# A change to a kernel

A Trainium2 kernel in Tile for eight cores. Each change is traced through the code before it is run; then its result is given, and at the end why.

## The inputs

From the reference program:

~~~python
kernel_name = 'mk_xattn_seq_d2_seqx_r2_c9be3d'
~~~

The reference program's inputs, by name, type and shape, before any split over the cores:

~~~text
x: bfloat16 [8, 100, 512]
ctx_1024: bfloat16 [8, 722, 512]
L0_xattn_wq: bfloat16 [512, 512]
L0_xattn_bq: bfloat16 [512]
L0_xattn_wk: bfloat16 [512, 512]
L0_xattn_bk: bfloat16 [512]
L0_xattn_wv: bfloat16 [512, 512]
L0_xattn_bv: bfloat16 [512]
L0_xattn_wo: bfloat16 [512, 512]
L0_xattn_bo: bfloat16 [512]
L0_xattn_ln1_g: bfloat16 [512]
L0_xattn_ln1_b: bfloat16 [512]
L0_xattn_ln2_g: bfloat16 [512]
L0_xattn_ln2_b: bfloat16 [512]
L0_xattn_w1: bfloat16 [512, 2048]
L0_xattn_b1: bfloat16 [2048]
L0_xattn_w2: bfloat16 [2048, 512]
L0_xattn_b2: bfloat16 [512]
L1_xattn_Wq: bfloat16 [512, 1024]
L1_xattn_Wk: bfloat16 [512, 1024]
L1_xattn_Wv: bfloat16 [512, 1024]
L1_xattn_Wfc: bfloat16 [1024, 512]
L1_xattn_gamma: bfloat16 [512]
L1_xattn_beta: bfloat16 [512]
~~~

## The kernel

This version passes the check below.

~~~python
from concourse import mybir
from concourse.libnrt import PhysicalAddress, get_dma_mask_from_physical, logical_to_physical_core_id
BF = mybir.dt.bfloat16
F32 = mybir.dt.float32
ACT = mybir.ActivationFunctionType
OP = mybir.AluOpType
AX = mybir.AxisListType
ENG = mybir.EngineType
SQ, SK, E = 100, 722, 512
SKP = 768
KT = 6
KN = [128] * 5 + [82]
TABLE = "natural_log_exp_and_others"
def input_shard_spec():
    b = ("core_a", "core_b", "hbm")
    return {"x": (b, None, None), "ctx_1024": (b, None, None)}
def kernel(tc, ins, outs):
    nc = tc.nc
    from contextlib import ExitStack
    from itertools import chain
    with ExitStack() as es:
        cst = es.enter_context(tc.sbuf_pool(name="cst", bufs=1))
        wk_ = es.enter_context(tc.sbuf_pool(name="work", bufs=3))
        pools = {}
        def psum(wide, narrow):
            if pools:
                pools["stack"].close()
            st = pools["stack"] = es.enter_context(ExitStack())
            pools["p1"] = st.enter_context(tc.psum_pool(name=f"p{wide}{len(names)}", bufs=wide, reuse_waits="tile"))
            pools["s"] = st.enter_context(tc.psum_pool(name=f"s{wide}{len(names)}", bufs=narrow, reuse_waits="tile"))
            names.append(wide)
        names = []
        es.enter_context(tc.manual_schedule(engines={ENG.PE, ENG.Activation, ENG.DVE, ENG.SP}))
        psum(2, 4)
        def T(shape, dt, name):
            return cst.tile(shape, dt, name=name)
        def P1T():
            return pools["p1"].tile([128, 2, 512], F32, name="p1")
        def S(shape=(128, 512), dt=F32):
            return pools["s"].tile(list(shape), dt, name="s")
        craw = T([128, KT, E], BF, "craw")
        xs = T([128, E], BF, "xs")
        ctx = ins["ctx_1024"]
        nc.sync.dma_start(out=craw[:, 0, :], in_=ctx[0, 0:128, :])
        nc.scalar.dma_start(out=craw[:, 1, :], in_=ctx[0, 128:256, :])
        nc.scalar.dma_start(out=craw[:, 2, :], in_=ctx[0, 256:384, :])
        nc.scalar.dma_start(out=craw[:, 3:5, :], in_=ctx[0, 384:640, :].rearrange("(t p) d -> p t d", p=128))
        def wtile(key, kt, n):
            return T([128, kt, n], BF, "w_" + key), ins[key][:, :].rearrange("(k p) n -> p k n", p=128)
        wk, wk_d = wtile("L0_xattn_wk", 4, 512)
        wq, wq_d = wtile("L0_xattn_wq", 4, 512)
        wv, wv_d = wtile("L0_xattn_wv", 4, 512)
        wo, wo_d = wtile("L0_xattn_wo", 4, 512)
        w1, w1_d = wtile("L0_xattn_w1", 4, 2048)
        w2, w2_d = wtile("L0_xattn_w2", 16, 512)
        Wk = [T([128, 4, 512], BF, f"Wk{i}") for i in range(2)]
        Wk_d = ins["L1_xattn_Wk"][:, :].rearrange("(k p) n -> p k n", p=128)
        Wq, Wq_d = wtile("L1_xattn_Wq", 4, 1024)
        Wv, Wv_d = wtile("L1_xattn_Wv", 4, 1024)
        Wf, Wf_d = wtile("L1_xattn_Wfc", 8, 512)
        for i in range(2):
            nc.sync.dma_start(out=Wv[:, 2 * i : 2 * i + 2, 0:512], in_=Wv_d[:, 2 * i : 2 * i + 2, 0:512])
        nc.sync.dma_start(out=craw[:82, 5, :], in_=ctx[0, 640:722, :])
        nc.sync.dma_start(out=xs[:SQ, :], in_=ins["x"][0, :, :])
        nc.sync.dma_start(out=Wk[0][:], in_=Wk_d[:, :, 0:512])
        nc.sync.dma_start(out=wk[:], in_=wk_d)
        nc.sync.dma_start(out=wq[:], in_=wq_d)
        nc.sync.dma_start(out=wv[:], in_=wv_d)
        nc.sync.dma_start(out=Wk[1][:], in_=Wk_d[:, :, 512:1024])
        nc.sync.dma_start(out=Wv[:, :, 512:1024], in_=Wv_d[:, :, 512:1024])
        nc.sync.dma_start(out=wo[:], in_=wo_d)
        for i in range(4):
            nc.sync.dma_start(out=w1[:, :, 512 * i : 512 * i + 512], in_=w1_d[:, :, 512 * i : 512 * i + 512])
        prmA = T([8, 128], BF, "prmA")
        prmC = T([12, 128], BF, "prmC")
        prmB = T([24, 128], BF, "prmB")
        for i, nme in enumerate(["ln1_g", "ln1_b"]):
            nc.scalar.dma_start(out=prmA[4 * i : 4 * i + 4, :], in_=ins["L0_xattn_" + nme][:].rearrange("(a b) -> a b", b=128))
        nc.scalar.preload_act_table_set(TABLE)
        ident = T([128, 128], BF, "ident")
        nc.gpsimd.memset(ident[:], 0.0)
        nc.gpsimd.affine_select(
            out=ident[:], in_=ident[:], compare_op=OP.not_equal, fill=1.0, base=0, pattern=[[-1, 128]], channel_multiplier=1
        )
        ones = T([1, 128], BF, "ones")
        nc.gpsimd.memset(ones[:], 1.0)
        eps_t = {}
        for e in (1e-5, 1e-6):
            t = T([128, 1], F32, "eps%d" % len(eps_t))
            nc.gpsimd.memset(t[:], e)
            eps_t[e] = t
        mv = T([128, KT + 1, 2], F32, "mv")
        nc.gpsimd.memset(mv[:], 1.0)
        for i, nme in enumerate(["bk", "bq", "bv"]):
            nc.gpsimd.dma_start(out=prmC[4 * i : 4 * i + 4, :], in_=ins["L0_xattn_" + nme][:].rearrange("(a b) -> a b", b=128))
        def bload(key):
            t = T([128, E], BF, "b_" + key)
            nc.gpsimd.dma_start(out=t[:], in_=ins[key][:].partition_broadcast(128))
            return t
        for i, (nme, r0, nr) in enumerate([("ln2_g", 0, 4), ("ln2_b", 4, 4), ("b1", 8, 16)]):
            nc.gpsimd.dma_start(out=prmB[r0 : r0 + nr, :], in_=ins["L0_xattn_" + nme][:].rearrange("(a b) -> a b", b=128))
        K0T = T([128, 4, SKP], BF, "K0T")
        QP = 112
        Q0T = T([128, 4, QP], BF, "Q0T")
        V0 = T([128, KT, 16, 33], BF, "V0")
        K1T = T([128, 8, SKP], BF, "K1T")
        V1 = T([128, KT, 16, 65], BF, "V1")
        Q1T = T([128, 8, SQ], BF, "Q1T")
        nc.gpsimd.memset(Q0T[:, :, SQ:QP], 0.0)
        nc.gpsimd.memset(K1T[:, :, SK:SKP], 0.0)
        nc.gpsimd.memset(V0[:, :, :, 32:33], 1.0)
        nc.gpsimd.memset(V1[:, :, :, 64:65], 1.0)
        sel1 = T([128, 128], BF, "sel1")
        nc.gpsimd.memset(sel1[:], 0.0)
        for r in range(2):
            nc.gpsimd.memset(sel1[64 * r : 64 * r + 1, :], 1.0)
        NM = 4
        ms = []
        for i in range(NM):
            m = T([128, 128], BF, f"m{i}")
            nc.gpsimd.memset(m[:], 0.0)
            ms.append(m)
        NP = 4
        pTs = []
        for i in range(NP):
            p = T([128, 2, KT, 128], BF, f"pT{i}")
            nc.gpsimd.memset(p[:, :, :, SQ:128], 0.0)
            pTs.append(p)
        xps = []
        for i in range(3):
            t = T([QP, 2, SKP], BF, f"xp{i}")
            nc.gpsimd.memset(t[:, :, SK:SKP], 0.0)
            xps.append(t)
        rows = T([1, 2, E], BF, "rows")
        nc.gpsimd.dma_start(out=rows[:, 0, :], in_=ins["L0_xattn_bo"][:].unsqueeze(0))
        b2B = bload("L0_xattn_b2")
        gaB = bload("L1_xattn_gamma")
        beB = bload("L1_xattn_beta")
        def rstd_of(out, var, eps):
            nc.scalar.activation(out, var, ACT.Ln, bias=eps_t[eps][: var.shape[0], :])
            nc.scalar.activation(out, out, ACT.Exp, scale=-0.5)
        every = T([128, 8, E], BF, "every")
        nc.gpsimd.memset(every[:SQ], 0.0)
        st = T([128, KT + 1, 6], F32, "st")
        rs = T([128, KT + 1, 1], F32, "rs")
        cn = T([128, KT, E], BF, "cn")
        xn = T([128, E], BF, "xn")
        cT = T([128, 4, SK], BF, "cT")
        nT = T([128, 4, SK], BF, "nT")
        def ln_stats(i, src, n):
            nc.vector.bn_stats(st[:n, i, :], src)
            nc.vector.bn_aggr(mv[:n, i, :], st[:n, i, :])
        def ln_apply(i, dst, src, n):
            nc.vector.tensor_scalar(dst, src, mv[:n, i, 0:1], rs[:n, i, :], OP.subtract, OP.mult)
        HK = [(0, 384), (384, 338)]
        def raw_tr(t):
            n = KN[t]
            ps = S((128, 4, 128), BF)
            for d in range(4):
                nc.tensor.transpose(ps[:, d, :n], craw[:n, t, d * 128 : (d + 1) * 128], ident[:n, :n])
            (nc.vector.tensor_copy if t < 2 else nc.scalar.copy)(cT[:, :, t * 128 : t * 128 + n], ps[:, :, :n])
        def ln_tr(hf, d, eng):
            k0, kw = HK[hf]
            ps = S((128, 384), BF)
            for t in range(3 * hf, 3 * hf + 3):
                n = KN[t]
                nc.tensor.transpose(
                    ps[:, t * 128 - k0 : t * 128 - k0 + n], cn[:n, t, d * 128 : (d + 1) * 128], ident[:n, :n]
                )
            if eng == 0:
                nc.vector.tensor_scalar(nT[:, d, k0 : k0 + kw], ps[:, :kw], G1[:, d : d + 1], B1[:, d : d + 1], OP.mult, OP.add)
            else:
                nc.scalar.activation(
                    nT[:, d, k0 : k0 + kw], ps[:, :kw], ACT.Identity, bias=B1[:, d : d + 1], scale=G1[:, d : d + 1]
                )
        def transp4(dst, src, scale=None, bias=None):
            ps = S((128, 4, 128), BF)
            for d in range(4):
                nc.tensor.transpose(ps[:, d, :SQ], src[:SQ, d * 128 : (d + 1) * 128], ident[:SQ, :SQ])
            if scale is None:
                nc.vector.tensor_copy(dst[:], ps[:, :, :SQ])
            else:
                for d in range(4):
                    nc.vector.tensor_scalar(
                        dst[:, d, :], ps[:, d, :SQ], scale[:, d : d + 1], bias[:, d : d + 1], OP.mult, OP.add
                    )
        def kproj(ps, j, w, src, hf):
            for d in range(4):
                yield nc.tensor.matmul(
                    ps, w[:, d, j * 128 : (j + 1) * 128], src[:, d, hf * 361 : hf * 361 + 361], start=d == 0, stop=d == 3
                )
        def vproj(ps, t, w, src, c0):
            for d in range(4):
                yield nc.tensor.matmul(
                    ps, src[:, d, t * 128 : t * 128 + KN[t]], w[:, d, c0 : c0 + 512], start=d == 0, stop=d == 3
                )
        def run(g):
            for _ in g:
                pass
        def k1_full(j):
            ps = P1T()
            for hf in range(2):
                run(kproj(ps[:, hf, :361], j % 4, Wk[j // 4], cT, hf))
            nc.scalar.copy(K1T[:, j, 0:SK].rearrange("p (h k) -> p h k", h=2), ps[:, :, :361])
        def bank(wide):
            if wide is None:
                return S()
            return P1T()[:, 0, :] if wide is True else wide
        onv = [False]
        def evac(dst, src):
            (nc.vector.tensor_copy if onv[0] else nc.scalar.copy)(dst, src)
        def k1_half(j, hf, wide=None):
            ps = bank(wide)
            yield from kproj(ps[:, :361], j % 4, Wk[j // 4], cT, hf)
            evac(K1T[:, j, hf * 361 : hf * 361 + 361], ps[:, :361])
        def k0_half(j, hf, wide=None):
            ps = bank(wide)
            yield from kproj(ps[:, :361], j, wk, nT, hf)
            if onv[0]:
                nc.vector.tensor_scalar(
                    K0T[:, j, hf * 361 : hf * 361 + 361], ps[:, :361], BK[:, j : j + 1], None, OP.add
                )
            else:
                nc.scalar.activation(
                    K0T[:, j, hf * 361 : hf * 361 + 361], ps[:, :361], ACT.Identity, bias=BK[:, j : j + 1]
                )
        def v1_half(t, hf, wide=None):
            n = KN[t]
            ps = bank(wide)
            yield from vproj(ps[:n, :], t, Wv, cT, hf * 512)
            evac(V1[:n, t, hf * 8 : hf * 8 + 8, 0:64], ps[:n, :].rearrange("p (h e) -> p h e", e=64))
        def v0_one(t, _, wide=None):
            n = KN[t]
            ps = bank(wide)
            yield from vproj(ps[:n, :], t, wv, nT, 0)
            evac(V0[:n, t, :, 0:32], ps[:n, :].rearrange("p (h e) -> p h e", e=32))
        def q_proj(dst, w, src, g, bias, n=4):
            ps = S((128, 4, 128), F32)
            for j in range(n):
                for d in range(4):
                    nc.tensor.matmul(
                        ps[:, j, :SQ], w[:, d, (g + j) * 128 : (g + j + 1) * 128], src[:, d, :], start=d == 0, stop=d == 3
                    )
            if bias is None:
                nc.scalar.copy(dst[:, g : g + n, :], ps[:, :n, :SQ])
            else:
                nc.vector.scalar_tensor_tensor(
                    dst[:, g : g + 4, :SQ],
                    ps[:, :, :SQ],
                    SC0,
                    bias.unsqueeze(2).to_broadcast([128, 4, SQ]),
                    OP.mult,
                    OP.add,
                )
        fill = []
        def unit(wide=None):
            f, a, b = fill.pop(0)
            return f(a, b, wide)
        def filler(k=1, on=False):
            onv[0] = on
            for _ in range(k):
                if fill:
                    run(unit())
            onv[0] = False
        warm = T([128, 512], BF, "warm")
        nc.vector.memset(warm[:], 0.0)
        wps = S()
        for i in range(5):
            nc.tensor.matmul(wps[:], warm[:, 0:128], warm[:])
        raw_tr(0)
        raw_tr(1)
        for t in range(5):
            ln_stats(t, craw[:, t, :], 128)
        run(v1_half(0, 0))
        raw_tr(2)
        run(v1_half(1, 0))
        raw_tr(3)
        raw_tr(4)
        run(v1_half(2, 0))
        raw_tr(5)
        rstd_of(rs[:, 0:3, 0], mv[:, 0:3, 1], 1e-5)
        run(v1_half(3, 0))
        ln_stats(5, craw[:82, 5, :], 82)
        ln_stats(6, xs[:SQ, :], SQ)
        for t in range(3):
            ln_apply(t, cn[:, t, :], craw[:, t, :], 128)
        pA_ps = S((128, 8), BF)
        nc.tensor.transpose(pA_ps[:, :8], prmA[:8, :], ident[:8, :8])
        PA = T([128, 8], F32, "PA")
        nc.vector.tensor_copy(PA[:], pA_ps[:, :8])
        G1, B1 = PA[:, 0:4], PA[:, 4:8]
        rstd_of(rs[:, 3:7, 0], mv[:, 3:7, 1], 1e-5)
        for t in range(3, 6):
            ln_apply(t, cn[: KN[t], t, :], craw[: KN[t], t, :], KN[t])
        ln_apply(6, xn[:SQ, :], xs[:SQ, :], SQ)
        run(v1_half(4, 0))
        for d in range(4):
            ln_tr(0, d, d % 2)
        run(v1_half(5, 0))
        k1_full(0)
        for d in range(4):
            ln_tr(1, d, d % 2)
        pC_ps = S((128, 12), BF)
        nc.tensor.transpose(pC_ps[:, :12], prmC[:12, :], ident[:12, :12])
        PC = T([128, 12], F32, "PC")
        nc.vector.tensor_copy(PC[:], pC_ps[:, :12])
        BK, BQ, BV = [PC[:, 4 * i : 4 * i + 4] for i in range(3)]
        SC0 = 1.0 / 32**0.5
        nc.vector.tensor_scalar(BQ, BQ, SC0, None, OP.mult)
        xnT = T([128, 4, SQ], BF, "xnT")
        transp4(xnT, xn, G1, B1)
        k1_full(1)
        run(k0_half(0, 0))
        run(k0_half(0, 1))
        q_proj(Q0T, wq, xnT, 0, BQ)
        run(k1_half(2, 0))
        OT0 = T([128, 4, SQ], BF, "OT0")
        neg1 = T([128, 2], F32, "neg1")
        nc.gpsimd.memset(neg1[:], -1.0)
        class Attn:
            def __init__(self, L):
                self.L = L
                self.QT, self.KT_, self.V, self.OT = (Q0T, K0T, V0, OT0) if L == 0 else (Q1T, K1T, V1, None)
                self.dh = 32 if L == 0 else 64
                self.R = 4 if L == 0 else 2
                self.sel = None if L == 0 else sel1
                self.scale = 1.0 / 32**0.5 if L == 0 else 1.0 / 8.0
                self.copy = nc.scalar.copy if L else nc.vector.tensor_copy
                self.mT = {}
                self.oq = None
                self.ready = None
                self.OTs = {}
                self.done = []
                self.n = 0
            def loc(self, p, k):
                h = 2 * p + k
                return h // self.R, (h % self.R) * self.dh
            def p1(self, p, k):
                j, a = self.loc(p, k)
                m = ms[p % NM]
                tl = P1T()
                for hf in range(2):
                    yield nc.tensor.matmul(
                        tl[:SQ, hf, :361],
                        self.QT[a : a + self.dh, j, :],
                        self.KT_[a : a + self.dh, j, hf * 361 : hf * 361 + 361],
                    )
                nc.vector.tensor_reduce(m[:SQ, a : a + 1], tl[:SQ, :, :361], AX.XY, OP.max, negate=True)
            def mt(self, p, ps):
                m = ms[p % NM]
                nc.tensor.transpose(ps[:, :SQ], m[:SQ, :], ident[:SQ, :SQ])
            def mt_copy(self, p, ps):
                mT = wk_.tile([128, SQ], BF, name="mT")
                self.copy(mT[:], ps[:, :SQ])
                self.mT[p] = mT
            def mtfin(self, p, upto=8, copy=None):
                ps = S((128, 3, 128), BF)
                mo = cst.tile([128, 3, SQ], BF, name=f"mo{self.n}")
                self.n += 1
                lo = hi = 1
                if p is not None:
                    nc.tensor.transpose(ps[:, 0, :SQ], ms[p % NM][:SQ, :], ident[:SQ, :SQ])
                    self.mT[p] = mo[:, 0, :]
                    lo = 0
                for j, oq in [x for x in self.done if x[0] <= upto]:
                    nc.tensor.transpose(ps[:, hi, :SQ], oq[:SQ].rearrange("p h e -> p (h e)"), ident[:SQ, :SQ])
                    self.OTs[j] = mo[:, hi, :]
                    hi += 1
                self.done = [x for x in self.done if x[0] > upto]
                (copy or self.copy)(mo[:, lo:hi, :], ps[:, lo:hi, :SQ])
            def p2(self, p, k, h, s=None):
                j, a = self.loc(p, k)
                dh = self.dh
                k0, k1 = ((0, 3, 6) if k and not self.L else (0, 2, 6))[h : h + 2]
                n = k1 - k0
                if s is None:
                    s = S()
                for i in range(n):
                    kt = k0 + i
                    yield nc.tensor.matmul(
                        s[:, i * SQ : (i + 1) * SQ],
                        self.KT_[a : a + dh, j, kt * 128 : kt * 128 + 128],
                        self.QT[a : a + dh, j, :],
                        start=i == 0,
                        stop=False,
                    )
                yield nc.tensor.matmul(
                    s[:, : n * SQ],
                    self.sel[a : a + dh, :],
                    self.mT[p][a : a + dh, :].unsqueeze(1).to_broadcast([dh, n, SQ]),
                    start=False,
                    stop=True,
                )
                nc.scalar.activation(
                    pTs[p % NP][:, k, k0:k1, :SQ],
                    s[:, : n * SQ].rearrange("p (k q) -> p k q", q=SQ),
                    ACT.Exp,
                    scale=self.scale,
                )
            def av(self, p):
                dh = self.dh
                w = dh + 1
                bank = S()
                o = bank[:, : 2 * w].rearrange("p (k e) -> p k e", k=2)
                ready, self.ready = self.ready, None
                if ready:
                    ft = bank[:, 256:320].bitcast(BF)
                    self.fin_tr(ready, ft)
                for k in (1, 0):
                    h = 2 * p + k
                    for kt in range(KT):
                        n = KN[kt]
                        nc.tensor.matmul(
                            o[:, k, :], pTs[p % NP][:n, k, kt, :], self.V[:n, kt, h, :], start=kt == 0, stop=kt == KT - 1
                        )
                ri = wk_.tile([128, 2], F32, name="ri")
                if self.L and p < 5:
                    os = wk_.tile([128, 2, w], F32, name="os")
                    nc.scalar.copy(os[:SQ], o[:SQ])
                    oq = T([128, 2, dh], BF, f"oqd{p}")
                    nc.gpsimd.tensor_tensor(ri[:SQ, :], os[:SQ, :, dh], neg1[:SQ, :], OP.pow)
                    nc.gpsimd.tensor_tensor(
                        oq[:SQ], os[:SQ, :, 0:dh], ri[:SQ, :].unsqueeze(2).to_broadcast([SQ, 2, dh]), OP.mult
                    )
                    self.done.append((p, oq))
                    return
                if self.L:
                    nc.vector.reciprocal(ri[:SQ, :], o[:SQ, :, dh])
                    oq = T([128, 2, dh], BF, f"oqd{p}")
                    nc.vector.tensor_tensor(
                        oq[:SQ], o[:SQ, :, 0:dh], ri[:SQ, :].unsqueeze(2).to_broadcast([SQ, 2, dh]), OP.mult
                    )
                    self.done.append((p, oq))
                    return
                nc.vector.reciprocal(ri[:SQ, :], o[:SQ, :, dh])
                if p % 2 == 0:
                    self.oq = wk_.tile([128, 4, dh], BF, name="oq0")
                c = 2 * (p % 2)
                nc.vector.tensor_tensor(
                    self.oq[:SQ, c : c + 2, :],
                    o[:SQ, :, 0:dh],
                    ri[:SQ, :].unsqueeze(2).to_broadcast([SQ, 2, dh]),
                    OP.mult,
                )
                if p % 2:
                    self.ready = (p // 2, self.oq)
                if ready:
                    self.fin_copy(ready, ft)
            def fin_tr(self, ready, ps):
                nc.tensor.transpose(ps[:, :SQ], ready[1][:SQ].rearrange("p h e -> p (h e)"), ident[:SQ, :SQ])
            def fin_copy(self, ready, ps):
                j = ready[0]
                nc.vector.tensor_scalar(self.OT[:, j, :], ps[:, :SQ], BV[:, j : j + 1], None, OP.add)
            def fin(self):
                ready, self.ready = self.ready, None
                ps = S((128, 128), BF)
                self.fin_tr(ready, ps)
                self.fin_copy(ready, ps)
        def inter(*gens):
            gens = [g for g in gens if g is not None]
            while gens:
                for g in list(gens):
                    try:
                        next(g)
                    except StopIteration:
                        gens.remove(g)
        def step(*gens, n=1):
            for _ in range(n):
                for g in gens:
                    next(g, None)
        fill += [(k0_half, 1, 0), (k0_half, 1, 1)] + [(v0_one, t, 0) for t in range(KT)]
        fill += [(k0_half, j, hf) for j in (2, 3) for hf in range(2)]
        fill += [(k1_half, 2, 1)] + [(k1_half, j, hf) for j in range(3, 8) for hf in range(2)]
        fill += [(v1_half, t, 1) for t in range(KT)]
        A = Attn(0)
        mx = [T([128, 2], F32, f"mx{i}") for i in range(4)]
        psum(3, 2)
        def scores(b):
            tl = [P1T(), P1T()]
            for hf in range(2):
                for k in range(2):
                    j, a = A.loc(b, k)
                    nc.tensor.matmul(
                        tl[k][:QP, hf, :361],
                        Q0T[a : a + 32, j, :],
                        K0T[a : a + 32, j, hf * 361 : hf * 361 + 361],
                    )
            for k in range(2):
                nc.vector.tensor_reduce(mx[b % 4][:QP, k : k + 1], tl[k][:QP, :, :361], AX.XY, OP.max, negate=True)
            return tl
        def expo(b, k, tl):
            nc.scalar.activation(
                xps[b % 3][:, k, 0:SK].rearrange("p (h c) -> p h c", h=2),
                tl[k][:QP, :, :361],
                ACT.Exp,
                bias=mx[b % 4][:QP, k : k + 1],
            )
        def transpose(b, k0, k1):
            nc.sync.dma_start_transpose(
                out=pTs[b % NP][:, k0:k1].rearrange("p h k q -> p (h k) q")[:, :, :QP],
                in_=xps[b % 3][:, k0:k1, :].rearrange("p h k -> p (h k)"),
            )
        def fin():
            if A.ready:
                A.fin()
        def w2_load(b):
            nc.sync.dma_start(out=w2[:, 2 * b : 2 * b + 2, :], in_=w2_d[:, 2 * b : 2 * b + 2, :])
        def second(b, tl):
            expo(b, 1, tl)
            transpose(b, 1, 2)
            if b < 5:
                w2_load(b)
        prev = None
        for b in range(8):
            d = b - 3
            if b:
                filler(1)
                second(b - 1, prev)
                if d >= 0:
                    A.av(d)
                else:
                    filler(1, True)
            prev = scores(b)
            if b == 7:
                psum(2, 4)
            run(unit(True)) if b == 0 else filler(1, b == 7)
            expo(b, 0, prev)
            transpose(b, 0, 1)
            if b == 0:
                filler(1)
        second(7, prev)
        for b in range(5, 8):
            w2_load(b)
        nc.sync.dma_start(out=Wq[:], in_=Wq_d)
        nc.sync.dma_start(out=Wf[:], in_=Wf_d)
        A.av(5)
        filler(1)
        filler(1, True)
        filler(1)
        A.av(6)
        filler(1)
        psx = P1T()
        psx = psx[:, 0, :]
        nc.tensor.matmul(psx[:SQ, :], ident[:SQ, :SQ], xs[:SQ, :], start=True, stop=False)
        nc.tensor.matmul(psx[:SQ, :], ones[0:1, :SQ], rows[0:1, 0, :], start=False, stop=False)
        for j in range(3):
            nc.tensor.matmul(psx[:SQ, :], OT0[:, j, :], wo[:, j, :], start=False, stop=False)
        A.av(7)
        A.fin()
        filler(1)
        nc.tensor.matmul(psx[:SQ, :], OT0[:, 3, :], wo[:, 3, :], start=False, stop=True)
        PB = T([128, 24], F32, "PB")
        st2 = T([128, 6], F32, "st2")
        mv2 = T([128, 2], F32, "mv2")
        rs2 = T([128, 1], F32, "rs2")
        yn = T([128, E], BF, "yn")
        nc.vector.bn_stats(st2[:SQ, :], psx[:SQ, :])
        nc.vector.bn_aggr(mv2[:SQ, :], st2[:SQ, :])
        rstd_of(rs2[:SQ, :], mv2[:SQ, 1:2], 1e-5)
        pB_ps = S((128, 24), BF)
        nc.tensor.transpose(pB_ps[:, :24], prmB[:24, :], ident[:24, :24])
        nc.vector.tensor_copy(PB[:], pB_ps[:, :24])
        filler(3)
        G2, B2, BH = PB[:, 0:4], PB[:, 4:8], PB[:, 8:24]
        nc.vector.tensor_scalar(yn[:SQ, :], psx[:SQ, :], mv2[:SQ, 0:1], rs2[:SQ, :], OP.subtract, OP.mult)
        ynT = T([128, 4, SQ], BF, "ynT")
        nc.scalar.preload_act_table(ACT.Gelu)
        transp4(ynT, yn, G2, B2)
        filler(1)
        x1b = T([128, E], BF, "x1b")
        nc.vector.tensor_tensor(x1b[:SQ, :], psx[:SQ, :], b2B[:SQ, :], OP.add)
        hT = T([128, 16, SQ], BF, "hT")
        for g in range(4):
            ps = S((128, 4, 128))
            for j in range(4):
                i = 4 * g + j
                for d in range(4):
                    nc.tensor.matmul(
                        ps[:, j, :SQ], w1[:, d, i * 128 : (i + 1) * 128], ynT[:, d, :], start=d == 0, stop=d == 3
                    )
            for j in range(4):
                i = 4 * g + j
                nc.scalar.activation(hT[:, i, :], ps[:, j, :SQ], ACT.Gelu, bias=BH[:, i : i + 1])
        ps = [S((128, 2, 128)) for _ in range(2)]
        for d in range(4):
            nc.tensor.matmul(
                ps[d // 2][:, d % 2, :SQ], x1b[:SQ, d * 128 : (d + 1) * 128], ident[:SQ, :SQ], start=d % 2 == 0, stop=False
            )
        for i in range(16):
            for d in range(4):
                nc.tensor.matmul(
                    ps[d // 2][:, d % 2, :SQ],
                    w2[:, i, d * 128 : (d + 1) * 128],
                    hT[:, i, :],
                    start=False,
                    stop=i == 15 and d % 2 == 1,
                )
        nc.scalar.preload_act_table_set(TABLE)
        x2T = T([128, 4, SQ], BF, "x2T")
        nc.vector.tensor_copy(x2T[:, 0:2, :], ps[0][:, :, :SQ])
        nc.scalar.copy(x2T[:, 2:4, :], ps[1][:, :, :SQ])
        filler(1)
        q_proj(Q1T, Wq, x2T, 0, None, 1)
        q_proj(Q1T, Wq, x2T, 1, None, 3)
        A = Attn(1)
        def fc(j):
            nc.tensor.matmul(psz[:SQ, :], A.OTs[j], Wf[:, j, :], start=False, stop=j == 7)
        def section(b, c):
            pa, pb = (A.p1(b, 0), A.p1(b, 1)) if b < 8 else (iter(()), iter(()))
            if c >= 0:
                s10, s00, s11, s01 = S(), S(), S(), S()
                q10, q00, q11, q01 = A.p2(c, 1, 0, s10), A.p2(c, 0, 0, s00), A.p2(c, 1, 1, s11), A.p2(c, 0, 1, s01)
            else:
                q10 = q00 = q11 = q01 = iter(())
            step(pa)
            step(q10, n=4)
            step(pa, pa)
            step(q11, n=4)
            step(q00, n=2)
            step(q11)
            step(q00, n=2)
            step(q11)
            step(q01, n=4)
            step(pb)
            step(q01)
            step(pb, pb)
            if b == 0:
                q_proj(Q1T, Wq, x2T, 4, None)
            if b < 2:
                filler(1)
            return q01
        for b in range(8):
            c, d = b - 2, b - 3
            last = section(b, c)
            if b:
                A.mtfin(b - 1, d - 2)
            step(last)
            if d >= 0:
                A.av(d)
        last = section(8, 6)
        step(last)
        A.mtfin(7, 3, nc.vector.tensor_copy)
        A.av(5)
        psz = P1T()
        psz = psz[:, 0, :]
        for d in range(4):
            nc.tensor.matmul(psz[:SQ, d * 128 : (d + 1) * 128], x2T[:, d, :], ident[:], start=d == 0, stop=False)
        fc(0)
        last = section(9, 7)
        step(last)
        fc(1)
        fc(2)
        A.mtfin(None, 5, nc.vector.tensor_copy)
        A.av(6)
        fc(3)
        fc(4)
        fc(5)
        A.mtfin(None, 6)
        A.av(7)
        fc(6)
        A.mtfin(None)
        fc(7)
        st3 = T([128, 6], F32, "st3")
        mv3 = T([128, 2], F32, "mv3")
        rs3 = T([128, 1], F32, "rs3")
        nc.vector.bn_stats(st3[:SQ, :], psz[:SQ, :])
        nc.vector.bn_aggr(mv3[:SQ, :], st3[:SQ, :])
        rstd_of(rs3[:SQ, :], mv3[:SQ, 1:2], 1e-6)
        zn = T([128, E], F32, "zn")
        nc.vector.scalar_tensor_tensor(zn[:SQ, :], psz[:SQ, :], mv3[:SQ, 0:1], gaB[:SQ, :], OP.subtract, OP.mult)
        mine = T([128, E], BF, "mine")
        nc.vector.scalar_tensor_tensor(mine[:SQ, :], zn[:SQ, :], rs3[:SQ, :], beB[:SQ, :], OP.mult, OP.add)
        with tc.collective(replica_groups=[list(range(8))], shared_outs=[every[:SQ]], sems=1) as cc:
            (recv,) = cc.sems
            for arm in tc.SwitchCoreId([ENG.Pool]):
                rank = arm.logical % 8
                root = logical_to_physical_core_id(arm.logical - rank, arm.node_id_4, trn_type="TRN2")
                if rank:
                    to = PhysicalAddress.from_phys(root)
                    cc.remote_dma(
                        every[:SQ, rank, :],
                        mine[:SQ, :],
                        remote_sem=recv,
                        pid=to.pnc,
                        routing_id=to.rid,
                        dma_engine_mask=get_dma_mask_from_physical(arm.pa.phys, root),
                    )
                else:
                    cc.wait_entry_barrier(synchronizes=[every[:SQ]])
                    inc = 0
                    for r in range(1, 8):
                        src = logical_to_physical_core_id(arm.logical + r, arm.node_id_4, trn_type="TRN2")
                        inc += bin(get_dma_mask_from_physical(src, root)).count("1")
                    cc.wait_inc(recv, inc, acquire=[every[:SQ]])
        out = outs[0]
        nc.scalar.dma_start(out=out[0, :, :], in_=mine[:SQ, :])
        nc.sync.dma_start(out=out[1:8, :, :].rearrange("r p f -> p r f"), in_=every[:SQ, 1:8, :])
~~~

## The check

Each version is built for the chip and then run in the instruction-level simulator with its race detector on. The run must end, and the outputs must be finite and agree with the reference within bounds. A version can fail by a data race, a semaphore race, a deadlock, NaN or inf, wrong values, a read of memory that it has not written, or a refusal by the build. The simulator fills memory that was never written with NaN and refuses most reads of bytes that still belong to an earlier tile. Tile gives a tile its slot at its first write; tiles of one tag take their slots in the order in which the code first writes them, while other ready work may be reordered; a deadlock over slots is found when the kernel is built.

## Change 1, to the kernel above

~~~diff
--- before.py
+++ after.py
@@ -521,9 +521,12 @@
                 else:
                     filler(1, True)
             prev = scores(b)
+            if b == 0:
+                run(unit(True))
+            elif b != 6:
+                filler(1, b == 7)
             if b == 7:
                 psum(2, 4)
-            run(unit(True)) if b == 0 else filler(1, b == 7)
             expo(b, 0, prev)
             transpose(b, 0, 1)
             if b == 0:
@@ -546,8 +549,8 @@
         for j in range(3):
             nc.tensor.matmul(psx[:SQ, :], OT0[:, j, :], wo[:, j, :], start=False, stop=False)
         A.av(7)
+        filler(1)
         A.fin()
-        filler(1)
         nc.tensor.matmul(psx[:SQ, :], OT0[:, 3, :], wo[:, 3, :], start=False, stop=True)
         PB = T([128, 24], F32, "PB")
         st2 = T([128, 6], F32, "st2")
@@ -560,7 +563,7 @@
         pB_ps = S((128, 24), BF)
         nc.tensor.transpose(pB_ps[:, :24], prmB[:24, :], ident[:24, :24])
         nc.vector.tensor_copy(PB[:], pB_ps[:, :24])
-        filler(3)
+        filler(2)
         G2, B2, BH = PB[:, 0:4], PB[:, 4:8], PB[:, 8:24]
         nc.vector.tensor_scalar(yn[:SQ, :], psx[:SQ, :], mv2[:SQ, 0:1], rs2[:SQ, :], OP.subtract, OP.mult)
         ynT = T([128, 4, SQ], BF, "ynT")
~~~

### Trace

1. Hunks, in order.
   - Hunk 1: inside `for b in range(8)`, the unit after `scores(b)` stays for b=0, is dropped for b=6, and for b=7 now runs before `psum(2, 4)`. It touches the `fill` list, PSUM tags `p1` and `s`, and K1T/V1.
   - Hunk 2: `filler(1)` moves ahead of `A.fin()`. It touches tag `s`, OT0 and one fill unit.
   - Hunk 3: `filler(3)` becomes `filler(2)`. It touches `fill`, tag `s` and K1T/V1.

2. Contents of `fill`. `(k0_half, 1, 0), (k0_half, 1, 1)` are items 0-1. Six `v0_one` are items 2-7. `k0_half` for j=2,3 are items 8-11. `k1_half, 2, 1` is item 12. `k1_half` for j=3..7 are items 13-22. `v1_half, t, 1` for t=0..5 are items 23-28. The total is 29.

3. Are early units still ready in the loop? The cumulative count after each trip is as follows.
   - b=0: `unit(True)` and `filler(1)` give 2.
   - b=1: three units give 5.
   - b=2: three units give 8, so V0 (items 2-7) is complete.
   - b=3: 10. b=4: 12. b=5: 14.
   - b=6: 15 (16 before the change).
   - b=7: 17 (18 before).

   `scores(2)` reads K0T j=1, items 0-1. `scores(4)` is issued with 11 taken and reads j=2, items 8-9. `scores(6)` is issued with 15 taken and reads j=3, items 10-11. `A.av(0)` at b=3 comes after 9 units. These deadlines all hold, because the dropped unit comes later than item 11.

4. Does the b=7 unit fit under the old pools? Before the switch, `psum(3, 2)` is in force: 3×2 + 2 = 8 banks. The unit is item 16, a `k1_half` with `wide=None`, and takes one of the two `s` slots. The preceding `s` users are the first b=7 unit and the `A.av(4)` bank, each evacuated by later printed instructions that wait on nothing from this unit. Its `evac` goes to VectorE (`on` is true), after the `tensor_reduce` of scores(7). The p1 tiles in `prev` are not needed by it. `psum(2, 4)` then uses 4 + 4 = 8 banks. `expo(7, ...)` reads `prev` after the pool switch, as was already coded. No slot cycle appears here.

5. Hunk 2: `A.av(7)` sets `self.ready = (p // 2, self.oq)`, that is (3, oq), after finishing ready work for earlier heads. The filler does not touch `A.ready`, and `A.fin()` still writes OT0[:, 3, :] before the matmul that reads `OT0[:, 3, :]`. The `oq0` tile is from a three-buffer tag, and the filler allocates none of it. `psx` accumulates in a `p1` bank while the filler uses an `s` bank, so its group is untouched.

6. Does the whole list still drain? Taken after the loop: 17. Three fillers after `A.av(5)`: 20. One after `A.av(6)`: 21. One around `A.fin()`: 22. `filler(2)`: 24. One after `transp4(ynT, ...)`: 25. One after the `x2T` copies: 26. `section` calls `filler(1)` only under `if b < 2`: 27 and 28. No other filler call exists. The old sum was 30 attempts for 29 items, with `if fill:` absorbing the extra. The new sum is 28.

7. Item 28, `(v1_half, 5, 1)`, is therefore never run. K1T is safe: items 12-22 are taken by 24, before section 0. Items 23-27 cover V1 t=0..4, half 1.

8. What else writes V1[:82, 5, 8:16, 0:64]? `run(v1_half(5, 0))` writes heads 0-7. `nc.gpsimd.memset(V1[:, :, :, 64:65], 1.0)` writes column 64 only. Nothing writes the rest.

9. Who reads it? `A.av(d)` for layer 1 with p=4 at b=7 takes k=1 first: h=9, kt=5, n=82. Its matmul reads `self.V[:n, kt, h, :]`, which is V1[:82, 5, 9, :], including 64 unwritten columns. This is `cst` memory, filled with NaN. p=5, 6 and 7 repeat the read for heads 10-15. Through o, oq, OTs and `fc(4)`..`fc(7)` it would reach psz, the statistics and `mine`.

10. Weighing: pool switching, reordered fin and loop deadlines hold. The missing V1 block is certain on every schedule. It is met first as an unwritten read by the PE matmul of `A.av(4)` in layer 1; NaN in the outputs is its consequence, if the read itself is not stopped. The forecast is failure by a read of never-written memory.

Verdict before the run: it reads memory that it has not written, or goes out of bounds (chance of passing: 2 in 100).

### Result

The version read memory that it had not written, or went out of bounds.

~~~text
concourse.bass_interp.WorkerFailure: Worker process crashed during simulation: 1 (exit code 1), 2 (exit code 1), 3 (exit code 1), 4 (exit code 1), 5 (exit code 1), 6 (exit code 1), 7 (exit code 1), 8 (exit code 1)
Worker 1 raised RuntimeError: Attempt to read data for sbuf tensor V1_169 (id: 31) accessed memory that's partially uninitialized
(The other workers' errors are in this exception's `raised`, and on stderr.)
~~~

## Trying a fix

Steps 6 to 9 found this fault: 28 unit calls face 29 entries, so (v1_half, 5, 1) never runs. The message's V1_169 is the tile V1, whose block [:82, 5, 8:16, 0:64] stays unwritten. A repair supplies one call before A.av(4); section 1 has no open score tiles.

~~~diff
--- before.py
+++ after.py
@@ -631,5 +631,5 @@
                 q_proj(Q1T, Wq, x2T, 4, None)
             if b < 2:
-                filler(1)
+                filler(1 + b)
             return q01
         for b in range(8):
~~~

Section 0 takes the 27th entry and section 1 the 28th and 29th, so V1 is complete before A.av(4) at b=7 reads head 9. Both units in section 1 use tag s while no p2 tile is open, and each is evacuated before A.mtfin writes its own tile. The remaining risk is a fault in the pool switch after the b=7 unit, which the first run may have hidden; its waits all point backwards. Chance of passing: 93 in 100.

The patched version passed the check.

The run confirms that a 29th attempt removes the unwritten read; the patched version was not run on a chip. The patch cures the fault and keeps every hunk, none proven alone; it restores one of the two attempts that the change dropped, so section 1 runs two units and the total is 29 against the kernel's 30. By the count, the `filler(1)` after the `x2T` copies could take the extra unit instead (not run). "each is evacuated before A.mtfin writes" is false: with four `s` slots the evacuations only stand earlier in the code.

## Why change 1 failed

An entry drawn by `fill.pop(0)` runs only if the attempts reach its place, so the whole list runs only if they reach its length; the rule comes from the code's own count, and the message bears it out. Before the change a thirtieth attempt stood spare, absorbed by `if fill:`, so one could be lost but not two. By the code a chip would be harmed too (not run): the last 82 context rows would meet stale SBUF bytes as values in eight heads, giving wrong output.

The trace in hindsight. Steps 6 to 9 decided it, and their counts hold on recount. Step 5 has one false clause: `A.av(7)` sets ready "after finishing ready work for earlier heads". `ready` for j=2 is set in `A.av(5)` and consumed in `A.av(6)`, so it is None when `A.av(7)` starts. The patched version's pass settles, for the simulator, the doubts of steps 4 and 5: the b=7 unit before `psum(2, 4)` and the filler before `A.fin()` both stand there unchanged.

To carry over. When a change drops or resizes calls that drain a shared work list, count all attempts against the list's length, then look for readers of what the last units write.
